# A change to a kernel

A Trainium2 kernel in raw Bass. Each change is traced through the code before it is run; then its result is given, and at the end why.

## The kernel

This version passes the check below. Parts that the changes do not touch are left out, as marked.

~~~python
import concourse.bass as bass
from concourse import mybir
from contextlib import ExitStack
def kernel_body(nc, x, w_attn, w_proj, ffn_wT, ffn_b, lora_downT, lora_upT, down_aux, up_auxT,
                            cond_cols, w_mod, ident_in, causal_in, decay_cols, out):
    fp32 = mybir.dt.float32
    bf16 = mybir.dt.bfloat16
    ALU = mybir.AluOpType
    ACT = mybir.ActivationFunctionType
    AX_X = mybir.AxisListType.X
    P = 128
    T, C = x.shape
    CH = C // P
    NT = T // P
    NH, HD = 16, 16
    PARTS = 3
    PAIRS = [(0, 0), (0, 1), (0, 2), (1, 0), (1, 1), (2, 0)]
    SROWS = len(PAIRS) * HD
    G = 4
    GT = G * P
    NG = NT // G
    EPS = 1e-5
    BANK = 512
    CW = 2 * BANK
    RING = 3
    WIN = 5
    VR = 8
    SCORE_SCALE = -0.25
    SUM_LIMIT = 1e37
    def chunks(i):
        return -(-(i + 1) * P // CW)
    def chunk_keys(i, c):
        n = (i + 1) * P
        return max(0, n - CW * (c + 1)), n - CW * c
    def blocks(i):
        return min(WIN, i + 1)
    def jobs(i):
        nb = blocks(i)
        return [(0, min(3, nb))] + ([(3, nb)] if nb > 3 else [])
    NCMAX = chunks(NT - 1)
    first_multi = min(i for i in range(NT) if chunks(i) > 1)
    chunk_base = [0]
    for i in range(NT):
        chunk_base.append(chunk_base[-1] + NH * chunks(i))
    older_base = [0]
    for i in range(NT):
        older_base.append(older_base[-1] + NH * (chunks(i) - 1))
    jobs_base = [0]
    for i in range(NT):
        jobs_base.append(jobs_base[-1] + len(jobs(i)) * NH)
    class Unit:
        def __init__(self, i, q, s):
            self.i, self.q, self.s = i, q, s
            self.h = q * 3 + s
            self.nc = chunks(i)
            self.buf = (i * NH + s) % RING
            self.jobs = jobs(i)
        def chunk(self, c):
            return self.h * self.nc + (chunk_base[self.i] + c)
        def units(self):
            return self.h + self.i * NH
        def older(self, c):
            return self.h * (self.nc - 1) + (older_base[self.i] + c - 1)
        def place(self, c):
            if self.nc <= 2:
                return (self.i * NH + self.s - c) % RING
            return 0 if c == 0 else 1 + (c - 1) % 2
        def place_free(self, c):
            prev = self.back(1)
            if self.nc == 1:
                n = self.chunk(0) - (RING - 1)
                return None if isinstance(n, int) and n <= 0 else n
            if self.nc == 2:
                return prev.chunk(0) + c
            if c == 0:
                return prev.chunk(0) + 1
            if c <= 2:
                last = max(range(1, prev.nc), key=lambda k: (prev.nc > 2 and k % 2 == c % 2, k))
                return prev.chunk(last) + 1
            return self.chunk(c - 2) + 1
        def slot(self):
            return (self.s - 1) % 3
        def groups_before_reuse(self):
            if isinstance(self.h, int) and self.h < 2:
                return self.i * GROUPS
            return self.q + (self.i * GROUPS + 1 + (self.s - 1) // 3)
        def groups_issued(self):
            if isinstance(self.h, int) and self.h < 2:
                return self.i * GROUPS + self.h
            return self.q + (self.i * GROUPS + (self.s + 2) // 3)
        def all_jobs(self):
            return self.h * len(self.jobs) + jobs_base[self.i]
        def back(self, lag):
            if isinstance(self.q, int):
                h = self.h - lag
                i = self.i
                if h < 0:
                    h, i = h + NH, i - 1
                return Unit(i, h // 3, h % 3) if i >= 0 else None
            s = self.s - lag
            return Unit(self.i, self.q + s // 3, s % 3)
    PEEL = 4
    def tile_units(eng, i, body):
        for h in range(PEEL):
            body(Unit(i, h // 3, h % 3), h)
        with eng.Fori(0, (NH - PEEL) // 3) as k:
            for r in range(3):
                s = PEEL + r
                body(Unit(i, k + s // 3, s % 3), None)
    TLAG = 2
    GROUPS = 1 + (NH - 1) // 3
    def paired(eng, n, body):
        for g in (0, 1):
            body(g, g, 0, g, n - 1 - g)
        with eng.Fori(1, n // 2 - 1) as k:
            for b in range(2):
                body(k * 2 + b, b, k, 2, 2)
        for g in (n - 2, n - 1):
            body(g, g % 2, g // 2, 2, n - 1 - g)
    parts_d = nc.dram_tensor("parts_d", [PARTS, 2, C, T], bf16, kind="Internal").ap()
    v_d = nc.dram_tensor("v_d", [T, C], fp32, kind="Internal").ap()
    y_d = nc.dram_tensor("y_d", [T, C], fp32, kind="Internal").ap()
    x_tiles = x.rearrange("(t p) c -> p t c", p=P)
    v_tiles = v_d.rearrange("(t p) c -> p t c", p=P)
    y_tiles = y_d.rearrange("(t p) c -> p t c", p=P)
    out_tiles = out.rearrange("(t p) c -> p t c", p=P)
    ctx = ExitStack()
    with ctx:
        def sb(name, shape, dt, scope=ctx):
            return scope.enter_context(nc.sbuf_tensor(name, shape, dt))
        def sem(name):
            return ctx.enter_context(nc.semaphore(name))
        k_stack = sb("k_stack", [SROWS, NH, T], bf16)
        ident = sb("ident", [P, P], fp32)
        ident_b = sb("ident_b", [P, P], bf16)
        causal = sb("causal", [P, P], bf16)
        wp_g = sb("wp_g", [P, CH, C], fp32)
        wf_g = sb("wf_g", [P, CH, C], fp32)
        f_bias = sb("f_bias", [P, C], fp32)
        eps_t = sb("eps_t", [P, 1], fp32)
        w_loaded = sem("w_loaded")
        aux_loaded = sem("aux_loaded")
        x_loaded = [sem(f"x_loaded{b}") for b in range(2)]
        v_step = sem("v_step")
        a_step = sem("a_step")
        pe_step = sem("pe_step")
        stat6_done = sem("stat6_done")
        stats_ready = sem("stats_ready")
        std_ready = sem("std_ready")
        rstd_done = sem("rstd_done")
        xn_ready = sem("xn_ready")
        xnT_ready = sem("xnT_ready")
        hT_by_act = sem("hT_by_act")
        hT_by_dve = sem("hT_by_dve")
        kq_ready = sem("kq_ready")
        v_ready = sem("v_ready")
        kq_out = sem("kq_out")
        v_out = sem("v_out")
# ... lines 159 to 166 left out
        with s1:
# ... lines 168 to 200 left out
            pt_ps = s1.enter_context(nc.psum_tensor("pt_ps", [P, CH, GT], fp32))
            kq_ps = s1.enter_context(nc.psum_tensor("kq_ps", [P, 4, GT], fp32))
            v_ps = s1.enter_context(nc.psum_tensor("v_ps", [P, G, C], fp32))
            w_ps = kq_ps
            KQ_OFF = [C, C + P, 0, P]
            SHIFT_A, SCALE_A, SHIFT_B, SCALE_B = range(4)
            MOD_OF = [0, 1, 3, 4]
# ... lines 208 to 212 left out
            def _(sp):
# ... lines 214 to 216 left out
                def load_x(g, b):
                    sp.dma_start(xs[:, b], x_tiles[:, bass.ds(g * G, G), :]).then_inc(x_loaded[b], 16)
# ... lines 219 to 225 left out
                def body(g, b, k, first, last):
                    tok = bass.ds(g * GT, GT)
                    if last >= 2:
                        sp.wait_ge(xn_ready, g + 1)
                        load_x(g + 2, b)
                    for n, ready in ((0, high_ready), (None, v_out), (1, mid_ready), (2, low_ready)):
                        sp.wait_ge(ready, g + 1)
                        if n is None:
                            sp.dma_start(v_tiles[:, bass.ds(g * G, G), :], v_sb).then_inc(v_stored[b], 16)
                            continue
                        for kq in range(2):
                            sp.dma_start(parts_d[n, kq].rearrange("(m p) t -> p m t", p=P)[:, :, tok],
                                         part[n][:, 2 * kq:2 * kq + 2, :]).then_inc(parts_stored[b], 16)
                    sp.wait_ge(parts_stored[b], (k + 1) * 96)
                    for j, (_, kp) in enumerate(PAIRS):
                        sp.dma_start(k_stack[HD * j:HD * (j + 1), :, tok],
                                     parts_d[kp, 0, :, tok].rearrange("(h d) t -> d h t", d=HD)).then_inc(k_loaded, 16)
                for g in range(NG):
                    body(g, g % 2, g // 2, min(g, 2), min(NG - 1 - g, 2))
                sp.wait_ge(k_loaded, 16 * len(PAIRS) * NG)
                for b in range(2):
                    sp.wait_ge(v_stored[b], 16 * (NG // 2))
# ... lines 248 to 252 left out
                def std(g, b):
                    act.wait_ge(stats_ready, g + 1)
                    nc.scalar.activation(sd[:, b, :], mv[:, b, :, 1], ACT.Sqrt, bias=eps_t[:, 0:1]).then_inc(std_ready, 1)
                def half_hT(g, b):
                    act.wait_ge(xnT_ready, g + 1)
                    nc.scalar.copy(hT[b][:, 0, :], pt_ps[:, 0, :]).then_inc(hT_by_act, 1)
# ... lines 259 to 262 left out
                def body(g, b, k, first, last):
                    if first >= 2:
                        act.wait_ge(low_ready, g - 1)
                    elif first == 0:
                        act.wait_ge(v_step, V_DONE)
                    for m in range(4):
                        act.wait_ge(kq_ready, g * 4 + (m + 1))
                        nc.scalar.activation(kq32[:, b, m, :], kq_ps[:, m, :], ACT.Identity, bias=kq_bias[:, m:m + 1]
                                             ).then_inc(kq_out, 1)
                    if last >= 1:
                        if first >= 1:
                            act.wait_ge(v_ready, g)
                        half_hT(g + 1, 1 - b)
                    if first >= 1:
                        act.wait_ge(parts_stored[1 - b], (k + b) * 96)
                    act.wait_ge(kq_out, g * 4 + 4)
                    nc.scalar.copy(part[0][:], kq32[:, b]).then_inc(high_ready, 1)
                    if last >= 2:
                        std(g + 2, b)
                    act.wait_ge(rest1_ready, g + 1)
                    nc.scalar.copy(part[1][:], kq32[:, b]).then_inc(mid_ready, 1)
                paired(act, NG, body)
            @block.gpsimd
            def _(pool):
                def body(g, b, k, first, last):
                    pool.wait_ge(mid_ready, g + 1)
                    nc.gpsimd.tensor_tensor(part[2][:], kq32[:, b], part[1][:], ALU.subtract).then_inc(low_ready, 1)
                paired(pool, NG, body)
            steps = [0]
            @block.vector
            def _(dve):
                def step(ins):
                    steps[0] += 1
                    ins.then_inc(v_step, 1)
                    return steps[0]
                def serial(ins):
                    dve.wait_ge(v_step, step(ins))
# ... lines 300 to 306 left out
                for cc in range(CH):
                    n = step(nc.vector.tensor_scalar(sil_bc[:, cc, :], ones_t[:], sil[:, cc:cc + 1], None, ALU.mult))
                assert n == V_SIL
                dve.wait_ge(pe_step, PE_MOD)
# ... lines 311 to 314 left out
                for a, v in ((0, SHIFT_A), (1, SHIFT_B)):
                    for cc in range(CH):
                        n = step(nc.vector.tensor_scalar(sh_bc[:, a, cc, :], ones_t[:], mod_c[:, v, cc:cc + 1], None, ALU.mult))
                assert n == V_SH
                for v in (SCALE_A, SCALE_B):
                    serial(nc.vector.tensor_scalar_add(mod_c[:, v, :], mod_c[:, v, :], 1.0))
                dve.wait_ge(pe_step, PE_BIAS)
                for cc in range(CH):
                    step(nc.vector.tensor_scalar(wa_f[:, cc, 0:C], wa[:, cc, 0:C], mod_c[:, SCALE_A, cc:cc + 1],
                                                 SCORE_SCALE, ALU.mult, ALU.mult))
                    step(nc.vector.tensor_scalar(wa_f[:, cc, C:3 * C], wa[:, cc, C:3 * C],
                                                 mod_c[:, SCALE_A, cc:cc + 1], None, ALU.mult))
                step(nc.vector.tensor_copy(kq_bias[:, 0:2], w_ps[:, 2, 0:2]))
                step(nc.vector.tensor_scalar(kq_bias[:, 2:4], w_ps[:, 2, 2:4], SCORE_SCALE, None, ALU.mult))
                serial(nc.vector.tensor_copy(v_bias[:], w_ps[:, 1, 0:C]))
                assert steps[0] == V_BIAS
# ... lines 331 to 351 left out
                def stats(g, b, k):
                    dve.wait_ge(x_loaded[b], (k + 1) * 16)
                    for t in range(G):
                        last = nc.vector.bn_stats(st6[:, b, t, :], xs[:, b, t, :])
                    last.then_inc(stat6_done, 1)
                def means(g, b):
                    for t in range(G):
                        last = nc.vector.bn_aggr(mv[:, b, t, :], st6[:, b, t, :])
                    last.then_inc(stats_ready, 1)
                def normalise(g, b):
                    dve.wait_ge(std_ready, g + 1)
                    nc.vector.reciprocal(rsd[:, b, :], sd[:, b, :]).then_inc(rstd_done, 1)
                    dve.wait_ge(rstd_done, g + 1)
                    for t in range(G):
                        last = nc.vector.tensor_scalar(xn[:, t, :], xs[:, b, t, :], mv[:, b, t, 0:1],
                                                       rsd[:, b, t:t + 1], ALU.subtract, ALU.mult)
                    last.then_inc(xn_ready, 1)
                def half_hT(g, b):
                    dve.wait_ge(xnT_ready, g + 1)
                    nc.vector.tensor_copy(hT[b][:, 1, :], pt_ps[:, 1, :]).then_inc(hT_by_dve, 1)
# ... lines 372 to 380 left out
                def body(g, b, k, first, last):
                    if last >= 1:
                        dve.wait_ge(xnT_ready, g + 1)
                        dve.wait_ge(stats_ready, g + 2)
                        normalise(g + 1, 1 - b)
                    if last >= 2:
                        stats(g + 2, b, k + 1)
                    if last >= 1:
                        if first >= 1:
                            dve.wait_ge(v_ready, g)
                        if last >= 2:
                            dve.wait_ge(stat6_done, g + 3)
                        half_hT(g + 1, 1 - b)
                    if last >= 2:
                        means(g + 2, b)
                    dve.wait_ge(high_ready, g + 1)
                    nc.vector.tensor_tensor(kq32[:, b], kq32[:, b], part[0][:], ALU.subtract).then_inc(rest1_ready, 1)
                    dve.wait_ge(v_ready, g + 1)
                    if first >= 1:
                        dve.wait_ge(v_stored[1 - b], (k + b) * 16)
                    nc.vector.tensor_tensor(v_sb, v_ps[:], v_bias[:].unsqueeze(1).to_broadcast([P, G, C]),
                                            ALU.add).then_inc(v_out, 1)
# ... lines 403 to 441 left out
                def transposes(g):
                    pe.wait_ge(xn_ready, g + 1)
                    for t in range(G):
                        for cc in range(CH):
                            last = nc.tensor.transpose(pt_ps[:, cc, P * t:P * (t + 1)], xn[:, t, P * cc:P * (cc + 1)], ident[:])
                    last.then_inc(xnT_ready, 1)
                transposes(0)
                def body(g, b, k, first, last):
                    pe.wait_ge(hT_by_act, g + 1)
                    pe.wait_ge(hT_by_dve, g + 1)
                    for m in range(4):
                        if first >= 1:
                            pe.wait_ge(kq_out, g * 4 + (m - 3))
                        for cc in range(CH):
                            mm = nc.tensor.matmul(kq_ps[:, m, :], wa_f[:, cc, KQ_OFF[m]:KQ_OFF[m] + P], hT[b][:, cc, :],
                                                  start=(cc == 0), stop=(cc == CH - 1))
                        mm.then_inc(kq_ready, 1)
                    if last >= 1:
                        transposes(g + 1)
                    if first >= 1:
                        pe.wait_ge(v_out, g)
                    for t in range(G):
                        for cc in range(CH):
                            mm = nc.tensor.matmul(v_ps[:, t, :], hT[b][:, cc, P * t:P * (t + 1)], wa_f[:, cc, 2 * C:3 * C],
                                                  start=(cc == 0), stop=(cc == CH - 1))
                    mm.then_inc(v_ready, 1)
                paired(pe, NG, body)
        redo = sb("redo", [1, 1], mybir.dt.int32)
        def attention(full):
            tag = "full_" if full else "fast_"
            s2 = ExitStack()
            q_loaded = [sem(tag + f"q_loaded{b}") for b in range(2)]
# ... lines 474 to 486 left out
            weight_ready = sem(tag + "weight_ready")
            y_out = sem(tag + "y_out")
            y_stored = [sem(tag + f"y_stored{b}") for b in range(2)]
            t_step = sem(tag + "t_step")
            zeroed = sem(tag + "zeroed")
            worst_ready = sem(tag + "worst_ready")
            worst_steps = 2 + 3 * NT
            with s2:
                q_stack = sb(tag + "q_stack", [SROWS, 2, NH, 2 * P], bf16, s2)
                probs = sb(tag + "probs", [P, RING, CW], fp32, s2)
                probsT = sb(tag + "probsT", [P, RING, WIN, P], fp32, s2)
                vals = sb(tag + "vals", [P, VR, C], fp32, s2)
                dec_c = sb(tag + "dec_c", [P, WIN, P], fp32, s2)
                worst = sb(tag + "worst", [P, NH], fp32, s2)
                worst_row = sb(tag + "worst_row", [P, 1], fp32, s2)
                TC = 32
                vstage0 = sb(tag + "vstage0", [P, WIN, 1, TC], fp32, s2)
                vstage = sb(tag + "vstage", [P, WIN, 3, TC], fp32, s2)
                yT_sb = sb(tag + "yT_sb", [3 * TC, GROUPS, P], fp32, s2)
                y_sb = sb(tag + "y_sb", [P, 2, C], fp32, s2)
                negmax = sb(tag + "negmax", [P, 2, NH, NCMAX], fp32, s2)
                sums = sb(tag + "sums", [P, 2, NH, NCMAX], fp32, s2)
                negtop = sb(tag + "negtop", [P, NH], fp32, s2)
                spread = sb(tag + "spread", [P, NH, NCMAX], fp32, s2)
                weight = sb(tag + "weight", [P, NH, NCMAX], fp32, s2)
                scaled = sb(tag + "scaled", [P, NH, NCMAX], fp32, s2)
                total = sb(tag + "total", [P, NH], fp32, s2)
                factor = sb(tag + "factor", [P, NH], fp32, s2)
                s_ps = s2.enter_context(nc.psum_tensor(tag + "s_ps", [P, RING, CW], fp32))
                t_ps = s2.enter_context(nc.psum_tensor(tag + "t_ps", [P, 2, BANK], fp32))
                g_ps = t_ps[:, 1, :]
                block = s2.enter_context(nc.Block())
                @block.sync
                def _(sp):
                    sp.dma_start(dec_c[:], decay_cols).then_inc(decay_loaded, 16)
                    def store_y(i):
                        sp.wait_ge(y_out, i + 1)
                        sp.dma_start(y_tiles[:, i, :], y_sb[:, i % 2, :]).then_inc(y_stored[i % 2], 16)
                    for m in range(NT // 2):
                        if m >= 2:
                            sp.wait_ge(head_ready, NH * (2 * m - 2))
                            if older_base[2 * m - 2] > 0:
                                sp.wait_ge(older_ready, older_base[2 * m - 2])
                        for j, (qp, _) in enumerate(PAIRS):
                            sp.dma_start(q_stack[HD * j:HD * (j + 1), m % 2, :, :],
                                         parts_d[qp, 1, :, 2 * P * m:2 * P * (m + 1)].rearrange("(h d) t -> d h t", d=HD)
                                         ).then_inc(q_loaded[m % 2], 16)
                        if m >= VR // 2:
                            sp.wait_ge(staged, GROUPS * (2 * m - VR + WIN + 1))
                        sp.dma_start(vals[:, (2 * m) % VR:(2 * m) % VR + 2, :], v_tiles[:, 2 * m:2 * m + 2, :]
                                     ).then_inc(vals_loaded[m % 2], 16)
                        for i in (2 * m - 4, 2 * m - 3):
                            if i >= 0:
                                store_y(i)
                    for i in range(NT - 4, NT):
                        store_y(i)
                    for b in range(2):
                        sp.wait_ge(y_stored[b], 16 * (NT // 2))
                def score_chunk(pe, u, c):
                    k0, k1 = chunk_keys(u.i, c)
                    b = u.place(c)
                    need = u.place_free(c)
                    if need is not None:
                        pe.wait_ge(exp_done, need)
                    q = q_stack[:, (u.i // 2) % 2, u.h, P * (u.i % 2):P * (u.i % 2 + 1)]
                    for o in range(0, k1 - k0, BANK):
                        n = min(BANK, k1 - k0 - o)
                        diag = c == 0 and k0 + o + n == k1
                        last = nc.tensor.matmul(s_ps[:, b, o:o + n], q, k_stack[:, u.h, k0 + o:k0 + o + n],
                                                start=True, stop=not diag)
                        if diag:
                            last = nc.tensor.matmul(s_ps[:, b, o + n - P:o + n], ident_b[:], causal[:], start=False, stop=True)
                    last.then_inc(head_ready if c == 0 else older_ready, 1)
                def transpose_job(pe, u, j):
                    if j == 0:
                        pe.wait_ge(exp_done, u.chunk(0) + 1)
                    prev = u.back(1)
                    if prev is not None and j < len(prev.jobs):
                        pe.wait_ge(job_out, prev.all_jobs() + (j + 1))
                    if j == 0 and isinstance(u.h, int) and u.h == 1 and u.i > 0:
                        pe.wait_ge(y_out, u.i)
                    if j == 1:
                        pe.wait_ge(group_out, u.groups_issued())
                    w0 = min(CW, (u.i + 1) * P)
                    b0, b1 = u.jobs[j]
                    for b in range(b0, b1):
                        lo = w0 - P * (blocks(u.i) - b)
                        last = nc.tensor.transpose(t_ps[:, j, P * (b - b0):P * (b - b0 + 1)], probs[:, u.buf, lo:lo + P], ident[:])
                    last.then_inc(job_ready, 1)
                def group_heads(u):
                    return [u] if isinstance(u.h, int) and u.h == 0 else [u.back(2), u.back(1), u]
                def values_group(pe, u, b0=0, b1=WIN):
                    n = u.q + u.i * GROUPS
                    if b0 == 0:
                        after = Unit(u.i, u.q, u.s + 1)
                        pe.wait_ge(job_out, after.all_jobs())
                        pe.wait_ge(staged, n + 1)
                        if not (isinstance(n, int) and n == 0):
                            pe.wait_ge(group_out, n)
                    heads = group_heads(u)
                    vs = vstage0 if len(heads) == 1 else vstage
                    nb = blocks(u.i)
                    for b in range(b0, min(b1, nb)):
                        for j, v in enumerate(heads):
                            last = nc.tensor.matmul(g_ps[TC * j:TC * (j + 1), 0:P], vs[:, b, j, :],
                                                    probsT[:, v.slot(), b, :], start=(b == 0), stop=(b == nb - 1))
                    if b1 >= nb:
                        last.then_inc(group_done, 1)
                def turn_back(pe, i):
                    last_t = Unit(i + 1, 0, 0) if i + 1 < NT else Unit(i, (NH - 1) // 3, (NH - 1) % 3)
                    pe.wait_ge(job_out, last_t.all_jobs() + 1)
                    pe.wait_ge(group_out, GROUPS * (i + 1))
                    for g in range(GROUPS):
                        w = TC if g == 0 else 3 * TC
                        o = 0 if g == 0 else TC + 3 * TC * (g - 1)
                        last = nc.tensor.transpose(t_ps[:, 0, o:o + w], yT_sb[0:w, g, :], ident[0:w, 0:w])
                    last.then_inc(back_ready, 1)
                @block.tensor
                def _(pe):
                    def body(u, peeled):
                        t = u.back(TLAG)
                        if peeled == 0 and u.i % 2 == 0:
                            pe.wait_ge(q_loaded[(u.i // 2) % 2], 96 * (u.i // 4 + 1))
                        prev = u.back(1)
                        older = list(range(1, prev.nc)) if prev is not None else []
                        for c in older[0:2]:
                            score_chunk(pe, prev, c)
                        if peeled == 2 and u.i > 0:
                            group = Unit(u.i - 1, (NH - 1) // 3, 0)
                        elif peeled == 3:
                            group = Unit(u.i, 0, 0)
                        else:
                            group = u.back(3) if peeled is None and u.s == 0 else None
                        SPLIT = 2
                        early = group is not None and prev.nc > 2 and blocks(group.i) > SPLIT and peeled != 3
                        if early:
                            values_group(pe, group, 0, SPLIT)
                        score_chunk(pe, u, 0)
                        if early:
                            for c in older[2:]:
                                score_chunk(pe, prev, c)
                            values_group(pe, group, SPLIT)
                        if peeled == 3 and u.i > 0:
                            turn_back(pe, u.i - 1)
                        if group is not None and not early:
                            values_group(pe, group)
                        if t is not None:
                            transpose_job(pe, t, 0)
                        if not early:
                            for c in older[2:]:
                                score_chunk(pe, prev, c)
                        if t is not None and len(t.jobs) > 1:
                            transpose_job(pe, t, 1)
                    for i in range(NT):
                        tile_units(pe, i, body)
                    for c in range(1, NCMAX):
                        score_chunk(pe, Unit(NT - 1, (NH - 1) // 3, (NH - 1) % 3), c)
                    for h in (NH - 2, NH - 1):
                        for j in range(2):
                            transpose_job(pe, Unit(NT - 1, h // 3, h % 3), j)
                    values_group(pe, Unit(NT - 1, (NH - 1) // 3, 0))
                    turn_back(pe, NT - 1)
                    if not full:
                        pe.wait_ge(t_step, worst_steps)
                        nc.tensor.transpose(t_ps[0:1, 1, 0:P], worst_row[:], ident[:]).then_inc(worst_ready, 1)
                @block.scalar
                def _(act):
                    def exponential(u, c):
                        k0, k1 = chunk_keys(u.i, c)
                        b = u.place(c)
                        if full:
                            act.wait_ge(max_ready, u.chunk(c) + 1)
                        elif c == 0:
                            act.wait_ge(max_ready, u.units() + 1)
                        else:
                            act.wait_ge(older_ready, u.older(c) + 1)
                        par = u.i % 2
                        cm = c if full else 0
                        dst = src = s_ps[:, b, 0:k1 - k0]
                        if c == 0:
                            old = u.back(RING)
                            if old is not None:
                                act.wait_ge(job_ready, old.all_jobs() + len(old.jobs))
                            dst = probs[:, u.buf, 0:k1 - k0]
                        nc.scalar.activation(dst, src, ACT.Exp, bias=negmax[:, par, u.h, cm:cm + 1], scale=-1.0,
                                             accum_out=sums[:, par, u.h, c:c + 1]).then_inc(exp_done, 1)
                    def weights(i):
                        act.wait_ge(spread_ready, i + 1 - first_multi)
                        n = chunks(i)
                        nc.scalar.activation(weight[:, :, 0:n], spread[:, :, 0:n], ACT.Exp).then_inc(weight_ready, 1)
                    def body(u, peeled):
                        for c in range(u.nc):
                            exponential(u, c)
                        if full and peeled == 0 and u.i > 0 and chunks(u.i - 1) > 1:
                            weights(u.i - 1)
                    for i in range(NT):
                        tile_units(act, i, body)
                    if full:
                        weights(NT - 1)
                @block.gpsimd
                def _(pool):
                    nc.gpsimd.memset(vstage0[:], 0.0).then_inc(zeroed, 1)
                    nc.gpsimd.memset(vstage[:], 0.0).then_inc(zeroed, 1)
                    pool.wait_ge(zeroed, 2)
                    def stage(i, q, heads):
                        nb = blocks(i)
                        kt = i + 1 - nb
                        vs, h = (vstage0, 0) if heads == 1 else (vstage, q * 3 + 1)
                        done = 0
                        while done < nb:
                            r = (kt + done) % VR
                            n = min(nb - done, VR - r)
                            src = vals[:, r:r + n, bass.ds(h * HD, heads * HD)].rearrange("p b (j d) -> p b j d", d=HD)
                            last = nc.gpsimd.tensor_copy(vs[:, done:done + n, :, 0:HD], src)
                            done += n
                        last.then_inc(staged, 1)
                    def last_group(i):
                        pool.wait_ge(group_done, GROUPS * i + GROUPS - 1)
                        stage(i, GROUPS - 2, 3)
                    def body(u, peeled):
                        if peeled == 0 and u.i > 0:
                            last_group(u.i - 1)
                        if peeled == 1:
                            if u.i % 2 == 0:
                                pool.wait_ge(vals_loaded[(u.i // 2) % 2], 16 * (u.i // 4 + 1))
                            stage(u.i, 0, 1)
                        if peeled is None and u.s == 1:
                            k = u.q - 1
                            pool.wait_ge(group_done, k + (GROUPS * u.i + 1))
                            stage(u.i, k, 3)
                    for i in range(NT):
                        tile_units(pool, i, body)
                    last_group(NT - 1)
                tsteps = [0]
                @block.vector
                def _(dve):
                    dve.wait_ge(decay_loaded, 16)
                    def serial(ins):
                        tsteps[0] += 1
                        ins.then_inc(t_step, 1)
                        dve.wait_ge(t_step, tsteps[0])
                    def evacuate(u, j):
                        if u is None or j >= len(u.jobs):
                            return
                        if j == 0:
                            need = u.groups_before_reuse()
                            if not isinstance(need, int) or need > 0:
                                dve.wait_ge(group_done, need)
                        dve.wait_ge(job_ready, u.all_jobs() + (j + 1))
                        b0, b1 = u.jobs[j]
                        src = t_ps[:, j, 0:P * (b1 - b0)].rearrange("p (b q) -> p b q", q=P)
                        d0 = WIN - blocks(u.i) + b0
                        nc.vector.tensor_tensor(probsT[:, u.slot(), b0:b1, :], src, dec_c[:, d0:d0 + b1 - b0, :],
                                                ALU.mult).then_inc(job_out, 1)
                    def maximum(u, c):
                        k0, k1 = chunk_keys(u.i, c)
                        b = u.place(c)
                        if c == 0:
                            dve.wait_ge(head_ready, u.units() + 1)
                        else:
                            dve.wait_ge(older_ready, u.older(c) + 1)
                        lo = 0 if full else max(0, k1 - k0 - P * WIN)
                        nc.vector.tensor_reduce(out=negmax[:, u.i % 2, u.h, c:c + 1], in_=s_ps[:, b, lo:k1 - k0],
                                                axis=AX_X, op=ALU.min).then_inc(max_ready, 1)
                    if not full:
                        serial(nc.vector.memset(worst[:], 0.0))
                    def spreads(i):
                        n = chunks(i)
                        dve.wait_ge(max_ready, chunk_base[i + 1])
                        if i > first_multi:
                            dve.wait_ge(weight_ready, i - first_multi)
                        serial(nc.vector.tensor_reduce(out=negtop[:], in_=negmax[:, i % 2, :, 0:n], axis=AX_X, op=ALU.min))
                        nc.vector.tensor_tensor(spread[:, :, 0:n], negtop[:].unsqueeze(2).to_broadcast([P, NH, n]),
                                                negmax[:, i % 2, :, 0:n], ALU.subtract).then_inc(spread_ready, 1)
                    def factors(i):
                        n = chunks(i)
                        dve.wait_ge(exp_done, chunk_base[i + 1])
                        if not full:
                            serial(nc.vector.reduce_sum(total[:], sums[:, i % 2, :, 0:n], axis=AX_X))
                            serial(nc.vector.tensor_tensor(worst[:], worst[:], total[:], ALU.max))
                            serial(nc.vector.reciprocal(factor[:], total[:]))
                            return
                        if n == 1:
                            serial(nc.vector.reciprocal(factor[:], sums[:, i % 2, :, 0]))
                            return
                        dve.wait_ge(weight_ready, i + 1 - first_multi)
                        serial(nc.vector.tensor_tensor(scaled[:, :, 0:n], weight[:, :, 0:n], sums[:, i % 2, :, 0:n], ALU.mult))
                        serial(nc.vector.reduce_sum(total[:], scaled[:, :, 0:n], axis=AX_X))
                        serial(nc.vector.reciprocal(total[:], total[:]))
                        serial(nc.vector.tensor_tensor(factor[:], total[:], weight[:, :, 0], ALU.mult))
                    def finish(i):
                        dve.wait_ge(back_ready, i + 1)
                        if i >= 2:
                            dve.wait_ge(y_stored[i % 2], 16 * (i // 2))
                        nc.vector.tensor_tensor(y_sb[:, i % 2, :].rearrange("p (h d) -> p h d", d=HD),
                                                t_ps[:, 0, :].rearrange("p (h w) -> p h w", w=TC)[:, :, 0:HD],
                                                factor[:].unsqueeze(2).to_broadcast([P, NH, HD]), ALU.mult).then_inc(y_out, 1)
                    def group_to_sb(u):
                        n = u.q + u.i * GROUPS
                        dve.wait_ge(group_done, n + 1)
                        if u.i > 0 and isinstance(u.h, int) and u.h == 0:
                            dve.wait_ge(back_ready, u.i)
                        w = TC * len(group_heads(u))
                        nc.vector.tensor_copy(yT_sb[0:w, u.q, :], g_ps[0:w, 0:P]).then_inc(group_out, 1)
                    def body(u, peeled):
                        t = u.back(TLAG)
                        prev = u.back(1)
                        older = list(range(1, prev.nc)) if full and prev is not None else []
                        for c in older[0:1]:
                            maximum(prev, c)
                        if not full:
                            maximum(u, 0)
                        if peeled == 2 and u.i > 0:
                            group_to_sb(Unit(u.i - 1, (NH - 1) // 3, 0))
                        if peeled == 3:
                            if u.i > 0:
                                finish(u.i - 1)
                            group_to_sb(Unit(u.i, 0, 0))
                        if peeled is None and u.s == 0:
                            group_to_sb(u.back(3))
                        evacuate(t, 0)
                        for c in older[1:2]:
                            maximum(prev, c)
                        evacuate(t, 1)
                        for c in older[2:]:
                            maximum(prev, c)
                        if full:
                            maximum(u, 0)
                        if u.i > 0:
                            if full and peeled == 0 and chunks(u.i - 1) > 1:
                                spreads(u.i - 1)
                            if peeled == 1:
                                factors(u.i - 1)
                    for i in range(NT):
                        tile_units(dve, i, body)
                    end = Unit(NT - 1, NH // 3, NH % 3)
                    for c in range(1, NCMAX if full else 1):
                        maximum(end.back(1), c)
                    for lag in range(TLAG, 0, -1):
                        for j in range(2):
                            evacuate(end.back(lag), j)
                    group_to_sb(Unit(NT - 1, (NH - 1) // 3, 0))
                    if full:
                        spreads(NT - 1)
                    factors(NT - 1)
                    finish(NT - 1)
                    if not full:
                        serial(nc.vector.tensor_reduce(out=worst_row[:], in_=worst[:], axis=AX_X, op=ALU.max))
                        nc.vector.wait_ge(worst_ready, 1)
                        serial(nc.vector.tensor_reduce(out=worst_row[0:1, :], in_=t_ps[0:1, 1, 0:P], axis=AX_X, op=ALU.max))
                        serial(nc.vector.tensor_scalar(redo[:], worst_row[0:1, :], SUM_LIMIT, None, ALU.is_gt))
        attention(False)
        again = nc.values_load(redo[0:1, 0:1], min_val=0, max_val=1)
        with nc.If(again > 0):
            attention(True)
        B3 = 2
        NB = NT // B3
        xy_loaded = [sem(f"xy_loaded{b}") for b in range(2)]
        yT_ready = sem("yT_ready")
        yT_out = sem("yT_out")
        att_ready = sem("att_ready")
        x2_done = sem("x2_done")
        var_ready = sem("var_ready")
        dev_ready = sem("dev_ready")
        n_ready = sem("n_ready")
        nT_ready = sem("nT_ready")
        nT_out = sem("nT_out")
        ff_ready = sem("ff_ready")
        biased = sem("biased")
        o_ready = sem("o_ready")
        o_stored = [sem(f"o_stored{b}") for b in range(2)]
        r_step = sem("r_step")
        s3 = ExitStack()
        with s3:
            x_sb = sb("x_sb", [P, 2, B3, C], fp32, s3)
            yy = sb("yy", [P, 2, B3, C], fp32, s3)
            yT = sb("yT", [P, 2, B3, CH, P], fp32, s3)
            x2 = sb("x2", [P, 2, B3, C], fp32, s3)
            x2b = sb("x2b", [P, 2, B3, C], fp32, s3)
            nrm = sb("nrm", [P, 2, B3, C], fp32, s3)
            nT = sb("nT", [P, 2, B3, CH, P], fp32, s3)
            o_sb = sb("o_sb", [P, 2, B3, C], fp32, s3)
            q6 = sb("q6", [P, B3, 6], fp32, s3)
            mv3 = sb("mv3", [P, 2, B3, 2], fp32, s3)
            sd3 = sb("sd3", [P, 2, B3], fp32, s3)
            rs3 = sb("rs3", [P, 2, B3], fp32, s3)
            yT_ps = s3.enter_context(nc.psum_tensor("yT_ps", [P, 2, B3, CH, P], fp32))
            at_ps = s3.enter_context(nc.psum_tensor("at_ps", [P, 2, B3, C], fp32))
            nT_ps = s3.enter_context(nc.psum_tensor("nT_ps", [P, 2, B3, CH, P], fp32))
            ff_ps = s3.enter_context(nc.psum_tensor("ff_ps", [P, 2, B3, C], fp32))
            block = s3.enter_context(nc.Block())
            @block.sync
            def _(sp):
                def load(m):
                    sp.dma_start(yy[:, m % 2], y_tiles[:, B3 * m:B3 * (m + 1), :]).then_inc(xy_loaded[m % 2], 16)
                    sp.dma_start(x_sb[:, m % 2], x_tiles[:, B3 * m:B3 * (m + 1), :]).then_inc(xy_loaded[m % 2], 16)
                load(0)
                load(1)
                for m in range(NB):
                    if m + 2 < NB:
                        sp.wait_ge(x2_done, m + 1)
                        load(m + 2)
                    sp.wait_ge(o_ready, m + 1)
                    sp.dma_start(out_tiles[:, B3 * m:B3 * (m + 1), :], o_sb[:, m % 2]).then_inc(o_stored[m % 2], 16)
                for b in range(2):
                    sp.wait_ge(o_stored[b], 16 * (NB // 2))
            @block.tensor
            def _(pe):
                def half_a(m):
                    b = m % 2
                    pe.wait_ge(xy_loaded[b], 32 * (m // 2 + 1))
                    if m >= 2:
                        pe.wait_ge(yT_out, m - 1)
                    for t in range(B3):
                        for cc in range(CH):
                            last = nc.tensor.transpose(yT_ps[:, b, t, cc, :], yy[:, b, t, P * cc:P * (cc + 1)], ident[:])
                    last.then_inc(yT_ready, 1)
                    pe.wait_ge(yT_out, m + 1)
                    if m >= 2:
                        pe.wait_ge(x2_done, m - 1)
                    for t in range(B3):
                        for cc in range(CH):
                            last = nc.tensor.matmul(at_ps[:, b, t, :], yT[:, b, t, cc, :], wp_g[:, cc, :],
                                                    start=(cc == 0), stop=(cc == CH - 1))
                    last.then_inc(att_ready, 1)
                def half_b(m):
                    b = m % 2
                    pe.wait_ge(n_ready, m + 1)
                    if m >= 2:
                        pe.wait_ge(nT_out, m - 1)
                    for t in range(B3):
                        for cc in range(CH):
                            last = nc.tensor.transpose(nT_ps[:, b, t, cc, :], nrm[:, b, t, P * cc:P * (cc + 1)], ident[:])
                    last.then_inc(nT_ready, 1)
                    pe.wait_ge(nT_out, m + 1)
                    if m >= 2:
                        pe.wait_ge(o_ready, m - 1)
                    for t in range(B3):
                        for cc in range(CH):
                            last = nc.tensor.matmul(ff_ps[:, b, t, :], nT[:, b, t, cc, :], wf_g[:, cc, :],
                                                    start=(cc == 0), stop=(cc == CH - 1))
                    last.then_inc(ff_ready, 1)
                half_a(0)
                for m in range(NB):
                    if m + 1 < NB:
                        half_a(m + 1)
                    half_b(m)
            @block.scalar
            def _(act):
                def half_a(m):
                    b = m % 2
                    act.wait_ge(yT_ready, m + 1)
                    if m >= 2:
                        act.wait_ge(att_ready, m - 1)
                    nc.scalar.copy(yT[:, b], yT_ps[:, b]).then_inc(yT_out, 1)
                    act.wait_ge(var_ready, m + 1)
                    if m >= 2:
                        act.wait_ge(n_ready, m - 1)
                    nc.scalar.activation(sd3[:, b, :], mv3[:, b, :, 1], ACT.Sqrt, bias=eps_t[:, 0:1]).then_inc(dev_ready, 1)
                def half_b(m):
                    b = m % 2
                    act.wait_ge(nT_ready, m + 1)
                    if m >= 2:
                        act.wait_ge(ff_ready, m - 1)
                    nc.scalar.copy(nT[:, b], nT_ps[:, b]).then_inc(nT_out, 1)
# ... lines 952 to 957 left out
            def _(pool):
                for m in range(NB):
                    b = m % 2
                    pool.wait_ge(x2_done, m + 1)
                    if m >= 2:
                        pool.wait_ge(o_ready, m - 1)
                    nc.gpsimd.tensor_tensor(x2b[:, b], x2[:, b], f_bias[:].unsqueeze(1).to_broadcast([P, B3, C]),
                                            ALU.add).then_inc(biased, 1)
# ... lines 966 to 968 left out
                def serial(ins):
                    rsteps[0] += 1
                    ins.then_inc(r_step, 1)
                    dve.wait_ge(r_step, rsteps[0])
# ... lines 973 to 986 left out
                def half_a2(m):
                    b = m % 2
                    dve.wait_ge(dev_ready, m + 1)
                    serial(nc.vector.reciprocal(rs3[:, b, :], sd3[:, b, :]))
                    if m >= 2:
                        dve.wait_ge(nT_ready, m - 1)
                    dve.wait_ge(var_ready, m + 1)
                    for t in range(B3):
                        last = nc.vector.tensor_scalar(nrm[:, b, t, :], x2[:, b, t, :], mv3[:, b, t, 0:1], rs3[:, b, t:t + 1],
                                                       ALU.subtract, ALU.mult)
                    last.then_inc(n_ready, 1)
                def half_b(m):
                    b = m % 2
                    dve.wait_ge(ff_ready, m + 1)
                    dve.wait_ge(biased, m + 1)
                    if m >= 2:
                        dve.wait_ge(o_stored[b], 16 * (m // 2))
                    nc.vector.tensor_tensor(o_sb[:, b], ff_ps[:, b], x2b[:, b], ALU.add).then_inc(o_ready, 1)
# ... lines 1005 to 1011 left out
def kernel(**inputs):
# ... lines 1013 to 1016 left out
    def a(name):
        return _np.asarray(inputs[name])
    P, WIN, LENGTH, ECHOIC = 128, 5, 512, 16
    ramp = _np.linspace(0.0, 1.0, LENGTH - ECHOIC + 1).astype(_np.float32)
    decay = 1.0 - _np.power(ramp, _np.float32(1.0 / _np.e))
    decay = _np.concatenate([_np.ones(ECHOIC - 1), decay]).astype(_np.float32)
    dist = _np.arange(P)[:, None] + P * (WIN - 1) - _np.arange(P * WIN)[None, :]
    rows = _np.where((dist >= 0) & (dist < LENGTH), decay[_np.clip(dist, 0, LENGTH - 1)], 0).astype(_np.float32)
    cols = rows.reshape(P, WIN, P).transpose(2, 1, 0)
    bf16 = _mybir.dt.np(_mybir.dt.bfloat16)
    causal = _np.where(_np.arange(P)[None, :] > _np.arange(P)[:, None], 1e30, 0.0).astype(bf16)
    ins = {
        "x": a("L0_attn_x")[0],
        "w_attn": a("L0_attn_W_attn"), "w_proj": a("L0_attn_W_proj"),
        "ffn_wT": a("L0_ffn_W").T, "ffn_b": a("L0_ffn_b")[None, :],
        "lora_downT": a("L0_ffn_lora_down").T, "lora_upT": a("L0_ffn_lora_up").T,
        "down_aux": a("L0_ffn_down_aux"), "up_auxT": a("L0_ffn_up_aux").T,
# ... lines 1034 to 1038 left out
    for name, v in ins.items():
        v = _np.ascontiguousarray(v)
        arrays[f"{name}_dram"] = v
        args.append(nc.dram_tensor(f"{name}_dram", v.shape, _mybir.dt.from_np(v.dtype), kind="ExternalInput").ap())
    out = nc.dram_tensor("out_dram", ins["x"].shape, _mybir.dt.float32, kind="ExternalOutput").ap()
    kernel_body(nc, *args, out)
    r = _run(nc, [arrays], core_ids=[0])
    return r.results[0]["out_dram"][None]
~~~

## The check

Each version is built for the chip and then run in the instruction-level simulator with its race detector on. The run must end, and the outputs must be finite and agree with the reference within bounds. A version can fail by a data race, a semaphore race, a deadlock, NaN or inf, wrong values, a read of memory that it has not written, or a refusal by the build. The simulator fills memory that was never written with NaN and refuses most reads of bytes that still belong to an earlier tile.

## Change 1, to the kernel above

~~~diff
--- before.py
+++ after.py
@@ -20,6 +20,7 @@
     GT = G * P
     NG = NT // G
     EPS = 1e-5
+    PV_E, PV_L, NO_E, NO_L, LAZY = "aSOb01", "SP01", "S0O1", "S01", 1
     BANK = 512
     CW = 2 * BANK
     RING = 3
@@ -619,24 +620,27 @@
                             group = u.back(3) if peeled is None and u.s == 0 else None
                         SPLIT = 2
                         early = group is not None and prev.nc > 2 and blocks(group.i) > SPLIT and peeled != 3
-                        if early:
-                            values_group(pe, group, 0, SPLIT)
-                        score_chunk(pe, u, 0)
-                        if early:
-                            for c in older[2:]:
-                                score_chunk(pe, prev, c)
-                            values_group(pe, group, SPLIT)
+                        order = (PV_E if early else PV_L) if group is not None else (NO_E if prev is not None and prev.nc > 2 else NO_L)
                         if peeled == 3 and u.i > 0:
-                            turn_back(pe, u.i - 1)
-                        if group is not None and not early:
-                            values_group(pe, group)
-                        if t is not None:
-                            transpose_job(pe, t, 0)
-                        if not early:
-                            for c in older[2:]:
-                                score_chunk(pe, prev, c)
-                        if t is not None and len(t.jobs) > 1:
-                            transpose_job(pe, t, 1)
+                            order = order[:order.index("S") + 1] + "B" + order[order.index("S") + 1:]
+                        for o in order:
+                            if o == "a":
+                                values_group(pe, group, 0, SPLIT)
+                            if o == "b":
+                                values_group(pe, group, SPLIT)
+                            if o == "P":
+                                values_group(pe, group)
+                            if o == "S":
+                                score_chunk(pe, u, 0)
+                            if o == "O":
+                                for c in older[2:]:
+                                    score_chunk(pe, prev, c)
+                            if o == "B":
+                                turn_back(pe, u.i - 1)
+                            if o == "0" and t is not None:
+                                transpose_job(pe, t, 0)
+                            if o == "1" and t is not None and len(t.jobs) > 1:
+                                transpose_job(pe, t, 1)
                     for i in range(NT):
                         tile_units(pe, i, body)
                     for c in range(1, NCMAX):
@@ -791,10 +795,11 @@
                     def body(u, peeled):
                         t = u.back(TLAG)
                         prev = u.back(1)
+                        lazy = u.nc <= 2 and LAZY
                         older = list(range(1, prev.nc)) if full and prev is not None else []
                         for c in older[0:1]:
                             maximum(prev, c)
-                        if not full:
+                        if not full and not lazy:
                             maximum(u, 0)
                         if peeled == 2 and u.i > 0:
                             group_to_sb(Unit(u.i - 1, (NH - 1) // 3, 0))
@@ -805,6 +810,8 @@
                         if peeled is None and u.s == 0:
                             group_to_sb(u.back(3))
                         evacuate(t, 0)
+                        if not full and lazy:
+                            maximum(u, 0)
                         for c in older[1:2]:
                             maximum(prev, c)
                         evacuate(t, 1)
~~~

### Trace

1. Hunks in order.
 - Hunk 1 adds the strings `PV_E, PV_L, NO_E, NO_L` and `LAZY = 1`. It touches no memory.
 - Hunk 2 rewrites the tensor engine's per-unit `body` in `attention`. A letter string now picks the order of `values_group`, `score_chunk`, `turn_back` and `transpose_job`. Buffers: `s_ps`, `t_ps`, `g_ps`. Semaphores: `head_ready`, `older_ready`, `exp_done`, `job_ready`, `job_out`, `staged`, `group_done`, `group_out`, `back_ready`, `y_out`.
 - Hunk 3 adds `lazy = u.nc <= 2 and LAZY` on the vector engine and skips the first `maximum(u, 0)` when lazy.
 - Hunk 4 issues that `maximum(u, 0)` after `evacuate(t, 0)`. It touches `negmax`, `s_ps`, `max_ready`.

2. Names and scope. The five new names are locals of `kernel_body`, read by closures. The loop `for o in order` rebinds `o` only inside `body`; `score_chunk` and `turn_back` have their own `o`. `order.index("S")` finds a letter in each of the four strings. No new tensor, operand or semaphore appears, so space and operand rules are unaffected.

3. Old order against new order, by case. The older chunks `older[0:2]` are still scored first in all cases.
 - Early (group present, `prev.nc > 2`, more than 2 blocks, not peeled 3): old a, S, O, b, 0, 1. New "aSOb01" is identical.
 - No group, `prev.nc > 2`: old S, 0, O, 1. New "S0O1" is identical.
 - No group, `prev.nc <= 2`: old S, 0, 1, with O empty. New "S01" is identical.
 - Group present, not early: old S, (B), P, 0, O, 1. New "SP01", or "SBP01" when B is inserted. The O step is gone here.

4. Can `older[2:]` be nonempty in that last case? `older = list(range(1, prev.nc))`, so `older[2:]` is nonempty from `prev.nc >= 4`. A group with `prev.nc > 2` escapes `early` through `blocks(group.i) > SPLIT` or `peeled != 3`. The blocks test cannot be the reason: nc above 2 needs i >= 16, where blocks is 5. The `peeled == 3` clause can: there `group = Unit(u.i, 0, 0)` and `early` is False whatever `prev.nc` is. So unit h=3 of every tile with nc >= 4 drops chunk 3 of h=2.

5. Which tiles have nc >= 4? `chunks(i)` = ceil((i+1)*128/1024) = ceil((i+1)/8). Tiles 0 to 7 give 1, 8 to 15 give 2, 16 to 23 give 3, 24 to 31 give 4. The fault therefore needs NT > 24. The value of T is not printed; the input setup stands in unseen lines. The printed code is written for more than three chunks: `place` uses `1 + (c - 1) % 2`, `place_free` has `return self.chunk(c - 2) + 1` for c >= 3, and `older[2:]` appears on both engines. The diff itself restricts laziness to `u.nc <= 2`. `k_stack` costs 32*T bytes per partition: T = 4096 gives 128 KiB. That is well inside the roughly 208 KiB usable that the Trainium skill's SBUF page gives, and 8192 would take 256 KiB, which does not fit. T = 4096, NT = 32, NCMAX = 4 fits the code best.

6. Follow tile i = 24 with NT = 32. Let B be `older_base[24]`, the count of `older_ready` on entry plus any chunks of the previous tile's last unit. Tile 23 has nc 3, and its h=15 chunks 1 and 2 are scored in the body of (24, 0) through `older[0:2]`.
 - Body h=1: prev is h=0, chunks 1, 2, and chunk 3 through "S0O1". `older_ready` reaches B+3.
 - Body h=2: prev is h=1, early with group (23, 5, 0). Chunks 1, 2, then O gives chunk 3. The count is B+6.
 - Body h=3: prev is h=2, chunks 1 and 2 give B+8. The order is "SBP01", so no chunk 3 is scored.
 
7. What waits for that chunk? The scalar engine runs `for c in range(u.nc): exponential(u, c)`. For h=2, c=3 in the fast pass it executes `act.wait_ge(older_ready, u.older(c) + 1)`, with `older(3)` = 2*3 + B + 2 = B+8, so the wait is for B+9. The count is B+8 after body h=3.

8. Could the next unit's chunk 1 supply the missing increment? It would raise the count to B+9 and turn the fault into shifted data. Body h=4 starts with `score_chunk(pe, prev, 1)` for prev = h=3. Its `place_free(1)` has nc 4 and c <= 2, and takes `prev` = h=2. The key `(k % 2 == 1, k)` over 1..3 picks k = 3. So the tensor engine waits for `exp_done` >= (h=2).chunk(3) + 1. That is the very activation blocked in step 7. PE waits on ACT and ACT waits on PE, so the cycle is closed. The `h` values here pass from the peeled body to the `Fori` with k=0 and give the same numbers: `Unit(24, 0 + 4//3, 1)` has h = 4.

9. Does the tensor engine reach body h=4, or stop earlier? In body h=3, S waits `place_free(0)` = (h=2).chunk(0)+1, which ACT has met. B and P wait on `job_out` of earlier units and on `group_out`; `transpose_job(t = h1)` waits on `exp_done` for h=1. All of h=1's chunks have been scored, so these can be met. Wherever it stands, nothing scores the missing chunk later: after the loops only the last unit's chunks 1 to 3 are scored.

10. The lazy move: does it make another cycle? Take a middle trip, i = 10, u = h 6, nc = 2. DVE now runs `group_to_sb(u.back(3))`, `evacuate(h4, 0)`, then `maximum(h6, 0)`. The evacuation needs PE's S(h6), P and job 0 of h4. S(h6) waits `exp_done >= prev.chunk(0)`, which covers units up to h4. Their maxima were issued in earlier DVE bodies. Job 0 of h4 waits on `exp_done` of h4, chunk 0. None of these requires max of h6, so no cycle forms.

11. Boundary trips of the lazy move. At i = 16, h = 0, nc is 3 and lazy is false. PE's S waits for `exp_done` of (15, 15) chunk 0, whose maximum came late in the previous DVE body, after `evacuate(13, 0)`; PE has issued that transpose in its previous body. At i = 0, h = 0, `evacuate(None, 0)` returns at once and the maximum follows. Every unit still increments `max_ready` once and in order, as `act.wait_ge(max_ready, u.units() + 1)` needs.

12. Races from the lazy move. `maximum(u, 0)` reads the `s_ps` slot of u. The next PE write there waits on `exp_done` for u, and ACT reaches that only after `max_ready`. For `negmax[:, i % 2]`, the readers of tile i-2 are finished before `factors(i-2)` passes its `exp_done` wait in tile i-1, ahead of this write. `full` keeps its own position of the maximum.

13. Weighing. The vector move closes on the `exp_done` and `max_ready` waits. The lost O in "SP01" at `peeled == 3` leaves ACT waiting for B+9 with B+8 supplied, while PE waits on that activation. It is certain on every schedule once NT > 24, and comes before any output. The remaining doubt is T: with three chunks or fewer the orders are equivalent. The forecast is a hang in the fast pass, at tile 24.

Verdict before the run: it deadlocks (chance of passing: 13 in 100).

### Result

The version deadlocked.

~~~text
DeadlockException: Deadlock detected!
simulate(): machine quiescent with 7 timeline(s) still parked — deadlock:
  Core 0: PE waits for ACT, ACT waits for PE.
  The program has branches, so an instruction said to be still to come may never run.
  Core 0: PE is stuck at I-48026 (FusedRegOps, just before kernel.py:556): fast_exp_done (Sem136) is 779 and must be >= 780. ACT I-15401 (Activation, kernel.py:675) would add 1, but ACT is stuck at it; 212 more instructions would add to it.
  Core 0: ACT is stuck at I-15401 (Activation, kernel.py:675): fast_older_ready (Sem134) is 392 and must be >= 393. PE I-8743 (Matmult, kernel.py:556) would add 1, but comes 4 instructions after I-48026, where PE is stuck; 151 more instructions would add to it.
  Core 0: SP is stuck at I-1122 (EventSemaphore, just before kernel.py:532): fast_head_ready (Sem133) is 388 and must be >= 416. PE I-8790 (Matmult, kernel.py:559) would add 1, but comes 16 instructions after I-48026, where PE is stuck; 51 more instructions would add to it.
  Core 0: DVE is stuck at I-49046 (FusedRegOps, just before kernel.py:753): fast_head_ready (Sem133) is 388 and must be >= 389. PE I-8790 (Matmult, kernel.py:559) would add 1, but comes 16 instructions after I-48026, where PE is stuck; 51 more instructions would add to it.
  Core 0: PL is stuck at I-48800 (FusedRegOps, just before kernel.py:704): fast_group_done (Sem140) is 145 and must be >= 146. PE I-9004 (Matmult, kernel.py:592) would add 1, but comes 94 instructions after I-48026, where PE is stuck; 22 more instructions would add to it.
~~~

## Trying a fix

Steps 4 to 8 found it: ACT needs `fast_older_ready` 393, B+9 with B = 384, for head 2's chunk 3; PE needs `fast_exp_done` 780, that chunk's activation. `PV_L` lacks the O; the repair restores it after "0".

~~~diff
--- before.py
+++ after.py
@@ -21,5 +21,5 @@
     NG = NT // G
     EPS = 1e-5
-    PV_E, PV_L, NO_E, NO_L, LAZY = "aSOb01", "SP01", "S0O1", "S01", 1
+    PV_E, PV_L, NO_E, NO_L, LAZY = "aSOb01", "SP0O1", "S0O1", "S01", 1
     BANK = 512
     CW = 2 * BANK
~~~

With "SP0O1", or "SBP0O1" at head 3, all four orders equal those of the passing kernel, so head 2's chunk 3 is scored before head 4 waits on it. `NO_L` needs no O, since `older[2:]` is empty there. The remaining risk is the lazy maximum: it covers only tiles 0 to 15, which the failed run had already gone through, and its waits close in the trace. Chance of passing: 96 in 100.

The patched version passed the check.

The run confirms that restoring "O" after "0" removes the deadlock and that the lazy maximum can stay beside it; the patched version was not run on a chip. The patch cures the fault and adds no wait that the passing kernel did not have. It gives up only the shorter late order, so the table again issues as the passing kernel did. No run shows that the `full` pass was entered.

## Why change 1 failed

The deciding rule comes from the code: each counted `wait_ge` needs an issued increment, and that increment must not lie behind the wait itself. Before the change, the block `if not early:` with `for c in older[2:]` kept this for the peeled body that never takes the early order. On a chip the same waits cannot be met, and the Trainium skill's page "Debugging Trainium Hangs" names unsatisfiable semaphore waits as a usual cause of a hang (not run).

The trace in hindsight. The forecast was right, and by the right cause. Steps 4 to 8 decided it, and they hold. The open doubt was T. The message settles what matters: the stall lies in tile 24, and the wait of SP for 416 = 16 * 26 belongs to m = 14, so NT is at least 30. The guess NT = 32 in step 5 was drawn from the printed code, because the lines that set T are left out, and it fits this. The lazy maximum, judged harmless in steps 10 to 12, has no fault in the message, and the patched version keeps it and passes.

To carry over. When branch-ordered issue code is rewritten as an order table, check for every combination of conditions, including special peeled trips at the largest chunk count, that each old action still has its letter and each counted wait its increment.
